# A change to a kernel

A Trainium2 kernel in Tile. Each change is traced through the code before it is run; then its result is given, and at the end why.

## The inputs

The reference program's inputs, by name, type and shape:

~~~text
L0_attn_x: float32 [8, 1024, 256]
L0_attn_w_qkv: float32 [768, 256]
L0_attn_w_proj: float32 [256, 256]
L0_attn_b_proj: float32 [256]
L0_ffn_gate_w: float32 [16, 256]
L0_ffn_gate_b: float32 [16]
L0_ffn_We1: float32 [16, 256, 128]
L0_ffn_be1: float32 [16, 128]
L0_ffn_We2: float32 [16, 128, 256]
L0_ffn_be2: float32 [16, 256]
L0_ffn_We3: float32 [16, 256, 128]
L0_ffn_be3: float32 [16, 128]
L0_ffn_ws1: float32 [256, 256]
L0_ffn_bs1: float32 [256]
L0_ffn_ws2: float32 [256, 256]
L0_ffn_bs2: float32 [256]
L0_ffn_ws3: float32 [256, 256]
L0_ffn_bs3: float32 [256]
~~~

## The kernel

This version passes the check below. Parts that the changes do not touch are left out, as marked.

~~~python
from contextlib import ExitStack
from functools import partial
import concourse.bass as bass
import concourse.tile as tile
from concourse import mybir
from concourse.ap import dram_disjoint_views
from concourse.masks import make_identity
from concourse._compat import with_exitstack
F32 = mybir.dt.float32
I32 = mybir.dt.int32
BF16 = mybir.dt.bfloat16
U32 = mybir.dt.uint32
AF = mybir.ActivationFunctionType
ALU = mybir.AluOpType
AX = mybir.AxisListType
PSUM = bass.MemoryType.PSUM
P = 128
BIG = 3.0e38
LN_EPS = 1e-5
ATTN_EPS = 1.1920928955078125e-07
@with_exitstack
def macaron_kernel(
# ... lines 23 to 39 left out
):
    nc = tc.nc
    B, N, D = x.shape
    E = wexp.shape[1]
    WROW = wexp.shape[2]
    HD = 16
    H = D // HD
    NT = N // P
    NC = D // P
    NS = ws1.shape[1] // P
    TB = 512
    TPB = TB // P
    NB = N // TB
    NG = 4
    EPG = E // NG
    T = B * N
    K = 2
    RB = 256
    NR = RB // P
    CAP = T + P
    DR = D + 8
    SKIP = 1 << 24
    HT = TPB
    VL = 8
    N1 = ((T - N) * K - E * (RB - 1)) // RB // VL * VL
    N2 = -(-((K * T - E) // P + E - NR * N1) // VL) * VL
    NBLK = N1 + N2 // NR
    NBH = -(-max(N1, N2 + 1) // VL) * VL
    MB = T // P
    USUAL = (K * T) // RB + E // NR // 2 + 1
    GC = P // HT
    const = ctx.enter_context(tc.tile_pool(name="const", bufs=1))
    wp = ctx.enter_context(tc.tile_pool(name="weights", bufs=1))
    xpool = ctx.enter_context(tc.tile_pool(name="xres", bufs=4))
    big = ctx.enter_context(tc.tile_pool(name="big", bufs=3))
    mid = ctx.enter_context(tc.tile_pool(name="mid", bufs=3))
    rp = ctx.enter_context(tc.tile_pool(name="route", bufs=1))
    ps_h = ctx.enter_context(tc.tile_pool(name="ps_h", bufs=2, space=PSUM))
    ps_y = ctx.enter_context(tc.tile_pool(name="ps_y", bufs=2, space=PSUM))
    ps_m = ctx.enter_context(tc.tile_pool(name="ps_m", bufs=2, space=PSUM))
    x_v = x.rearrange("b (p j) d -> b p j d", p=P)
    out_v = out.rearrange("b (p j) d -> b p j d", p=P)
    xs_d = tc.dram_tile([E * CAP + RB, DR], F32, name="xs_d")
    xs_views = dram_disjoint_views(xs_d, B * NT * K + E + 2)
    ys_d = tc.dram_tile([K * T, D], F32, name="ys_d")
# ... lines 85 to 88 left out
    def load_x(b, src, pieces=1):
        xt = xpool.tile([P, NT, D], F32, tag="x", name=f"x_{b}")
        n = NT // pieces
        for i in range(pieces):
            nc.sync.dma_start(
                out=xt[:, i * n : (i + 1) * n, :], in_=src[:, i * n : (i + 1) * n, :]
            )
        return xt
    xs = {0: load_x(0, x_v[0], 4)}
    ws1_sb = wp.tile([P, NC, NS * P], F32, name="ws1_sb")
    ws3_sb = wp.tile([P, NC, NS * P], F32, name="ws3_sb")
    ws2_sb = wp.tile([P, NS, D], F32, name="ws2_sb")
    nc.sync.dma_start(out=ws1_sb[:], in_=ws1.rearrange("(c p) i -> p c i", p=P))
    nc.sync.dma_start(out=ws3_sb[:], in_=ws3.rearrange("(c p) i -> p c i", p=P))
    gwT = wp.tile([P, NC, GC], F32, name="gwT")
    nc.vector.memset(gwT[:], 0.0)
    nc.sync.dma_start(out=gwT[:, :, 0:E], in_=gate_wT.rearrange("(c p) e -> p c e", p=P))
    bc = const.tile([P, 2 * NS], F32, name="bc")
# ... lines 107 to 109 left out
    gb = const.tile([P, E], F32, name="gb")
    nc.sync.dma_start(out=gb[:], in_=gate_b.partition_broadcast(P))
    hb2 = const.tile([P, D], F32, name="hb2")
    nc.sync.dma_start(out=hb2[:], in_=bs2.partition_broadcast(P))
    nc.vector.tensor_scalar(hb2[:], hb2[:], 0.5, None, ALU.mult)
    bpj = const.tile([P, D], F32, name="bpj")
    nc.sync.dma_start(out=bpj[:], in_=b_proj.partition_broadcast(P))
    wall = wp.tile([P, E, WROW], F32, name="wall")
    wqk_sb = wp.tile([P, NC, 2 * D], F32, name="wqk_sb")
    wv_sb = wp.tile([P, NC, D], F32, name="wv_sb")
    wproj_sb = wp.tile([P, NC, D], F32, name="wproj_sb")
    HALF = TPB * D
    E_KEPT = E - -(-8 * HALF // WROW)
    def lent(i, name):
        o = E_KEPT * WROW + i * HALF
        return wall.rearrange("p e w -> p (e w)")[:, o : o + HALF]
    def load_experts(lo):
        for g in range(4):
            es = slice(lo + g * (E - lo) // 4, lo + (g + 1) * (E - lo) // 4)
            nc.sync.dma_start(out=wall[:, es, :], in_=wexp[:, es, :])
    def load_late_weights():
        load_experts(0)
        nc.sync.dma_start(out=wqk_sb[:], in_=w_qkT.rearrange("(c p) f -> p c f", p=P))
        nc.sync.dma_start(out=wv_sb[:], in_=w_v.rearrange("(c p) f -> p c f", p=P))
        nc.sync.dma_start(out=wproj_sb[:], in_=w_projT.rearrange("(c p) f -> p c f", p=P))
    ident = const.tile([P, P], F32, name="ident")
    make_identity(nc, ident[:])
    eps_ln = const.tile([P, 1], F32, name="eps_ln")
    nc.gpsimd.memset(eps_ln[:], LN_EPS)
    early = rp.tile([P, 1], F32, tag="rstd", name="early", bufs=2)
    nc.scalar.activation(early[:], eps_ln[:], AF.Sqrt)
    def ramp(n, first, step, name):
        t = const.tile([P, n], F32, name=name)
        nc.gpsimd.iota(
            t[:], pattern=[[step, n]], base=first, channel_multiplier=0,
            allow_small_or_imprecise_dtypes=True,
        )
        return t
    rev = ramp(E, E, -1, "rev")
    eoff = ramp(E, 0, CAP, "eoff")
    iblk = ramp(NBH, 0, 1, "iblk")
    gm1 = ramp(NG, -1, 1, "gm1")
    before = const.tile([P, NG, NG], F32, name="before")
    nc.gpsimd.memset(before[:], 1.0)
    nc.gpsimd.affine_select(
        out=before[:], in_=before[:], pattern=[[-1, NG], [1, NG]],
        compare_op=ALU.is_gt, fill=0.0, base=0, channel_multiplier=0,
    )
    headmask = const.tile([P, P // HD, HD], F32, name="headmask")
    nc.gpsimd.memset(headmask[:], 1.0)
    nc.gpsimd.affine_select(
        out=headmask[:], in_=headmask[:], pattern=[[-HD, P // HD], [0, HD]],
        compare_op=ALU.is_ge, fill=0.0, base=0, channel_multiplier=1,
    )
    nc.gpsimd.affine_select(
        out=headmask[:], in_=headmask[:], pattern=[[HD, P // HD], [0, HD]],
        compare_op=ALU.is_ge, fill=0.0, base=HD - 1, channel_multiplier=-1,
    )
    mask2d = headmask.rearrange("p h d -> p (h d)")
    ones = const.tile([P, P], F32, name="ones")
    nc.gpsimd.memset(ones[:], 1.0)
    ones_c = const.tile([P, P], BF16, name="ones_c")
    nc.gpsimd.memset(ones_c[:], 1.0)
    nlow = const.tile([P, P], BF16, name="nlow")
    nc.gpsimd.memset(nlow[:], -1.0)
    nc.gpsimd.affine_select(
        out=nlow[:], in_=nlow[:], pattern=[[-1, P]], compare_op=ALU.is_ge, fill=0.0,
        base=0, channel_multiplier=1,
    )
    scanm = const.tile([P, E, NT], BF16, name="scanm")
    nc.gpsimd.memset(scanm[:], 1.0)
    nc.gpsimd.memset(scanm[:, :, 0:1], 0.0)
    NXT, NXT_KEPT = 6, 2
    shared_room = {}
    def room(name):
        if "pool" in shared_room:
            shared_room.pop("ctx").close()
        shared_room["ctx"] = ExitStack()
        shared_room["pool"] = shared_room["ctx"].enter_context(
            tc.tile_pool(name=name, bufs=1, reuse_waits="tile")
        )
        shared_room["turn"] = 0
    def half(tag, shape, name, dtype=F32):
        if tag == "xnT":
            n = shared_room["turn"] % NXT
            shared_room["turn"] += 1
            if n < NXT - NXT_KEPT:
                return shared_room["pool"].tile(
                    shape, dtype, tag=tag, name=name, bufs=NXT - NXT_KEPT
                )
            return big.tile(shape, dtype, tag=tag, name=name, bufs=NXT_KEPT)
        return big.tile(shape, dtype, tag=tag, name=name, bufs={"xn": 8, "k": 2}[tag])
    def biases(which):
        room(f"biases{which}")
        b2 = shared_room["pool"].tile([P, E, D], F32, tag="b2", name=f"b2_{which}", bufs=1)
        for g in range(4):
            es = slice(g * E // 4, (g + 1) * E // 4)
            nc.sync.dma_start(out=b2[:, es, :], in_=be2[es, :].partition_broadcast(P))
        shared_room["turn"] = NXT - NXT_KEPT
        return b2
# ... lines 210 to 212 left out
    def layernorm(xt, name, res, width, parts=1):
        n = NT // parts
        for part in range(parts):
            mv = rp.tile([P, n, 2], F32, tag="mv", name=f"mv_{name}_{part}", bufs=2)
            for t in range(n):
                st = rp.tile([P, 6], F32, tag="st", name=f"st_{name}_{part}_{t}", bufs=4)
# ... lines 219 to 222 left out
            rstd = rp.tile([P, n], F32, tag="rstd", name=f"rstd_{name}_{part}", bufs=2)
            nc.scalar.activation(rstd[:], mv[:, :, 1], AF.Sqrt, bias=eps_ln[:])
            nc.vector.reciprocal(rstd[:], rstd[:])
            nmr = rp.tile([P, n], F32, tag="nmr", name=f"nmr_{name}_{part}", bufs=2)
            nc.vector.scalar_tensor_tensor(
                nmr[:], mv[:, :, 0], -1.0, rstd[:], ALU.mult, ALU.mult
            )
            for i in range(n):
                h, t = divmod(part * n + i, HT)
                if t == 0:
                    res.append(half("xn", [P, HT, width], f"xn_{name}_{h}"))
                    if width == D + 1:
                        nc.gpsimd.memset(res[h][:, :, D : D + 1], 1.0)
                nc.scalar.activation(
                    res[h][:, t, 0:D], xt[:, part * n + i, :], AF.Identity,
# ... lines 238 to 241 left out
    def transposed(xns, name, res, places=None):
        for nb, xn in enumerate(xns):
            xnT = places[nb] if places else half("xnT", [P, NC, TB], f"xnT_{name}_{nb}")
            for c in range(NC):
                pt = ps_m.tile([P, TPB, P], F32, tag="m", name=f"pt_{name}_{nb}_{c}")
                for t in range(TPB):
                    nc.tensor.transpose(
                        pt[:, t, :], xn[:, t, c * P : (c + 1) * P], ident[:]
                    )
                nc.scalar.copy(xnT[:, c, :], pt.rearrange("p t n -> p (t n)"))
            res.append(xnT)
            yield
    def tile_of(halves, c, j):
        return halves[j // HT][:, c, (j % HT) * P : (j % HT + 1) * P]
    def pick_first_max(vals, n, name, oh):
        mx = rp.tile([P, NT], F32, tag="mx", name=f"mx_{name}")
        nc.vector.tensor_reduce(mx[:], vals, axis=AX.X, op=ALU.max)
        nc.vector.tensor_tensor(
            oh, vals, mx[:].unsqueeze(2).to_broadcast([P, NT, n]), ALU.is_equal
        )
        nc.vector.tensor_tensor(
            oh, oh, rev[:, E - n : E].unsqueeze(1).to_broadcast([P, NT, n]), ALU.mult
        )
        nc.vector.tensor_reduce(mx[:], oh, axis=AX.X, op=ALU.max)
        nc.vector.tensor_tensor(
            oh, oh, mx[:].unsqueeze(2).to_broadcast([P, NT, n]), ALU.is_equal
        )
    def layernorm_both(xt, name, res):
        for h in range(NB):
            res.append(half("xn", [P, HT, DR], f"xn_{name}_{h}"))
        tiles = [(xt[:, j, :], res[j // HT][:, j % HT, 0:D]) for j in range(NT)]
        mv = rp.tile([P, HT, 2], F32, tag="mv", name=f"mv_{name}", bufs=2)
        sums = rp.tile([P, HT, 2], F32, tag="mv", name=f"sums_{name}", bufs=2)
        rstd = rp.tile([P, NT], F32, tag="rstd", name=f"rstd_{name}", bufs=2)
        nmr = rp.tile([P, NT], F32, tag="nmr", name=f"nmr_{name}", bufs=2)
        one, two = slice(0, HT), slice(HT, NT)
        for t in range(HT):
            st = rp.tile([P, 6], F32, tag="st", name=f"st_{name}_{t}", bufs=4)
            nc.vector.bn_stats(out=st[:], in_=tiles[t][0])
            nc.vector.bn_aggr(out=mv[:, t, :], in_=st[:])
            x_, xn = tiles[HT + t]
            nc.scalar.activation(xn, x_, AF.Identity, accum_out=sums[:, t, 0:1])
            if t % 2:
                yield
        nc.vector.tensor_scalar(nmr[:, two], sums[:, :, 0], -1.0 / D, None, ALU.mult)
        for t in range(HT):
            x_, xn = tiles[HT + t]
            nc.scalar.activation(
                xn, x_, AF.Square, bias=nmr[:, HT + t : HT + t + 1],
                accum_out=sums[:, t, 1:2],
            )
            if t % 2:
                yield
        nc.scalar.activation(rstd[:, one], mv[:, :, 1], AF.Sqrt, bias=eps_ln[:])
        nc.scalar.activation(
            rstd[:, two], sums[:, :, 1], AF.Sqrt, bias=eps_ln[:], scale=1.0 / D
        )
        nc.vector.reciprocal(rstd[:], rstd[:])
        nc.vector.scalar_tensor_tensor(
            nmr[:, one], mv[:, :, 0], -1.0, rstd[:, one], ALU.mult, ALU.mult
        )
        nc.vector.tensor_tensor(nmr[:, two], nmr[:, two], rstd[:, two], ALU.mult)
        for j, (x_, xn) in enumerate(tiles):
            nc.scalar.activation(
                xn, x_, AF.Identity, bias=nmr[:, j : j + 1], scale=rstd[:, j : j + 1]
            )
            if j % HT == HT - 1:
                yield
    def new_base(which):
        base = rp.tile([P, E], F32, tag="base", name=f"base_{which}", bufs=2)
        nc.gpsimd.tensor_copy(base[:], eoff[:])
        return base
    def route(base, which, b, xns, xnT, fine=False):
        name = f"{which}_{b}"
        pgT = ps_m.tile([P, NB, P], F32, tag="m", name=f"pgT_{name}")
        for nb in range(NB):
            for c in range(NC):
                for t in range(HT):
                    g = slice(t * GC, (t + 1) * GC)
                    nc.tensor.matmul(
                        pgT[g, nb, :], gwT[:, c, :], xnT[nb][:, c, t * P : (t + 1) * P],
                        start=(c == 0), stop=(c == NC - 1), tile_position=(0, t * GC),
                    )
        gT = mid.tile([P, NB, P], F32, tag="hb", name=f"gT_{name}", bufs=3)
        nc.scalar.copy(gT[:], pgT[:])
        yield
        pgs = ps_m.tile([P, NT, GC], F32, tag="m", name=f"pg_{name}")
        for nb in range(NB):
            nc.tensor.transpose(
                pgs[:, nb * HT : (nb + 1) * HT, :].rearrange("p t e -> p (t e)"),
                gT[:, nb, :], ident[:],
            )
        pg = pgs[:, :, 0:E]
        sm = rp.tile([P, NT], F32, tag="sm", name=f"sm_{name}")
        pr = rp.tile([P, NT, E], F32, tag="pr", name=f"pr_{name}")
        nc.vector.tensor_reduce(sm[:], pg, axis=AX.X, op=ALU.max)
        nc.vector.tensor_tensor(
            pr[:], pg, sm[:].unsqueeze(2).to_broadcast([P, NT, E]), ALU.subtract
        )
        nc.scalar.activation(pr[:], pr[:], AF.Exp)
        nc.vector.tensor_reduce(sm[:], pr[:], axis=AX.X, op=ALU.add)
        nc.vector.reciprocal(sm[:], sm[:])
        nc.vector.tensor_tensor(
            pr[:], pr[:], sm[:].unsqueeze(2).to_broadcast([P, NT, E]), ALU.mult
        )
        yield
        sc = rp.tile([P, NT, E], F32, tag="sc", name=f"sc_{name}")
        nc.vector.tensor_tensor(
            sc[:], pr[:], gb[:].unsqueeze(1).to_broadcast([P, NT, E]), ALU.add
        )
        pairs = sc.rearrange("p j (q two) -> p (j q) two", two=2)
        npair = NT * E // 2
        hi = rp.tile([P, npair], F32, tag="hi", name=f"hi_{name}")
        lo = rp.tile([P, npair], F32, tag="lo", name=f"lo_{name}")
        nc.vector.tensor_tensor(hi[:], pairs[:, :, 0], pairs[:, :, 1], ALU.max)
        nc.vector.tensor_tensor(lo[:], pairs[:, :, 0], pairs[:, :, 1], ALU.min)
        hv = hi.rearrange("p (g two) -> p g two", two=2)
        lv = lo.rearrange("p (g two) -> p g two", two=2)
        gs = rp.tile([P, NT, NG], F32, tag="gs", name=f"gs_{name}")
        g2 = rp.tile([P, NT * NG], F32, tag="g2", name=f"g2_{name}")
        l2 = rp.tile([P, NT * NG], F32, tag="l2", name=f"l2_{name}")
        gsv = gs.rearrange("p j g -> p (j g)")
        nc.vector.tensor_tensor(l2[:], lv[:, :, 0], lv[:, :, 1], ALU.max)
        nc.vector.tensor_tensor(g2[:], hv[:, :, 0], hv[:, :, 1], ALU.min)
        nc.vector.tensor_tensor(g2[:], g2[:], l2[:], ALU.max)
        nc.vector.tensor_tensor(gsv, hv[:, :, 0], hv[:, :, 1], ALU.max)
        nc.vector.tensor_tensor(gsv, gsv, g2[:], ALU.add)
        yield
        cg = rp.tile([P, NT, NG, NG], F32, tag="cum", name=f"cg_{name}")
        nc.vector.tensor_tensor(
            cg[:], gs[:].unsqueeze(3).to_broadcast([P, NT, NG, NG]),
            gs[:].unsqueeze(2).to_broadcast([P, NT, NG, NG]), ALU.is_ge,
        )
        nc.vector.tensor_tensor(
            cg[:], cg[:], before[:].unsqueeze(1).to_broadcast([P, NT, NG, NG]), ALU.mult
        )
        won = rp.tile([P, NT, NG], F32, tag="won", name=f"won_{name}")
        lost = rp.tile([P, NT, NG], F32, tag="lost", name=f"lost_{name}")
        nc.vector.tensor_reduce(lost[:], cg.rearrange("p j a g -> p j g a"), axis=AX.X, op=ALU.add)
        nc.vector.tensor_reduce(won[:], cg[:], axis=AX.X, op=ALU.add)
        nc.vector.tensor_tensor(lost[:], lost[:], won[:], ALU.subtract)
        nc.vector.tensor_tensor(
            lost[:], lost[:], gm1[:].unsqueeze(1).to_broadcast([P, NT, NG]), ALU.is_ge
        )
        scv = sc.rearrange("p j (g e) -> p (j g) e", e=EPG)
        nc.vector.scalar_tensor_tensor(
            scv,
            lost.rearrange("p j g -> p (j g)").unsqueeze(2).to_broadcast([P, NT * NG, EPG]),
            -BIG, scv, ALU.mult, ALU.add,
        )
        yield
        oh = rp.tile([P, NT, K, E], F32, tag="oh", name=f"oh_{name}")
        rest = rp.tile([P, NT, E], F32, tag="sel", name=f"rest_{name}")
        pick_first_max(sc[:], E, f"{name}a", oh[:, :, 0, :])
        nc.vector.scalar_tensor_tensor(rest[:], oh[:, :, 0, :], -BIG, sc[:], ALU.mult, ALU.add)
        yield
        pick_first_max(rest[:], E, f"{name}b", oh[:, :, 1, :])
        sel = rp.tile([P, E, NT], BF16, tag="sel", name=f"sel_{name}")
        cum = rp.tile([P, E, NT], BF16, tag="cum", name=f"cum_{name}")
# ... lines 401 to 403 left out
        nc.vector.tensor_tensor_scan(
            cum.rearrange("p e j -> p (e j)"), scanm.rearrange("p e j -> p (e j)"),
            sel.rearrange("p e j -> p (e j)"), 0.0, ALU.mult, ALU.add,
        )
        if fine:
            yield
        pr_ = ps_m.tile([P, E * NT + E], F32, tag="m", name=f"prk_{name}")
        nc.tensor.matmul(
            pr_[:, 0 : E * NT], nlow[:], sel.rearrange("p e j -> p (e j)"),
            start=True, stop=False,
        )
        nc.tensor.matmul(
            pr_[:, 0 : E * NT], ones_c[:], cum.rearrange("p e j -> p (e j)"),
            start=False, stop=True,
        )
        nc.tensor.matmul(
            pr_[:, E * NT : E * NT + E], ones_c[:], cum[:, :, NT - 1], start=True, stop=True
        )
        yield
        tmp2 = rp.tile([P, NT, K, E], F32, tag="tmp", name=f"tmpw_{name}")
        nc.vector.tensor_tensor(
            tmp2[:], oh[:], pr[:].unsqueeze(2).to_broadcast([P, NT, K, E]), ALU.mult
        )
        cw = rp.tile([P, NT, K], F32, tag="cw", name=f"cw_{name}", bufs=2)
        nc.vector.tensor_reduce(cw[:], tmp2[:], axis=AX.X, op=ALU.add)
        rk = rp.tile([P, E, NT], F32, tag="sc", name=f"rk_{name}")
        nc.vector.tensor_tensor(
            rk[:], pr_[:, 0 : E * NT].rearrange("p (e j) -> p e j", j=NT),
            base[:].unsqueeze(2).to_broadcast([P, E, NT]), ALU.add,
        )
        nc.vector.tensor_tensor(base[:], base[:], pr_[:, E * NT : E * NT + E], ALU.add)
        tmp = rp.tile([P, NT, K, E], F32, tag="tmp", name=f"tmp_{name}")
        nc.vector.tensor_tensor(
            tmp[:], oh[:],
            rk.rearrange("p e j -> p j e").unsqueeze(2).to_broadcast([P, NT, K, E]),
            ALU.mult,
        )
        row = rp.tile([P, NT, K], F32, tag="row", name=f"row_{name}")
        nc.vector.tensor_reduce(row[:], tmp[:], axis=AX.X, op=ALU.add)
        rowi = rp.tile([P, NT, K], I32, tag="rowi", name=f"rowi_{name}", bufs=2)
        nc.vector.tensor_copy(rowi[:], row[:])
        yield
        for k in range(K):
            for nb in range(NB):
                xn = xns[nb]
                js = slice(nb * HT, (nb + 1) * HT)
                nc.gpsimd.iota(
                    xn[:, :, D:DR], pattern=[[1, HT], [0, DR - D]],
                    base=k * T + b * N + nb * HT, channel_multiplier=NT,
                    allow_small_or_imprecise_dtypes=True,
                )
                nc.gpsimd.tensor_scalar(
                    xn[:, :, D + 1 : D + 2], cw[:, js, k : k + 1], 0.5, None, ALU.mult
                )
                for t in range(HT):
                    j = nb * HT + t
                    v = xs_views[(b * NT + j) * K + k]
                    nc.gpsimd.indirect_dma_start(
                        out=v[:, :],
                        out_offset=bass.IndirectOffsetOnAxis(
                            ap=rowi[:, j, k : k + 1], axis=0
                        ),
                        in_=xn[:, t, :], in_offset=None,
                    )
                    if fine:
                        yield
                if not fine:
                    yield
    def counts(base, name, unit):
        cnt = rp.tile([1, E], F32, tag="cnt", name=f"cnt_{name}", bufs=2)
        nc.vector.tensor_tensor(cnt[:], base[0:1, :], eoff[0:1, :], ALU.subtract)
        nc.vector.tensor_scalar(cnt[:], cnt[:], 1.0 / unit, None, ALU.mult)
        return cnt
    def whole(cnt, name, op):
        more = half("xn", [1, E, MB], f"more_{name}")
        nc.vector.tensor_tensor(
            more[:], cnt[:].unsqueeze(2).to_broadcast([1, E, MB]),
            iblk[0:1, 0:MB].unsqueeze(1).to_broadcast([1, E, MB]), op,
        )
        nblk = rp.tile([1, E], F32, tag="nb", name=f"nb_{name}")
        nc.vector.tensor_reduce(nblk[:], more[:], axis=AX.X, op=ALU.add)
        return nblk
    def listed(nblk, off, name, res, unit):
        end = rp.tile([1, E], F32, tag="end", name=f"end_{name}")
        nc.vector.tensor_tensor_scan(end[:], ones[0:1, 0:E], nblk[:], 0.0, ALU.mult, ALU.add)
        after = half("xn", [1, NBH, E], f"after_{name}", BF16)
        nc.vector.tensor_tensor(
            after[:], iblk[0:1, :].unsqueeze(2).to_broadcast([1, NBH, E]),
            end[:].unsqueeze(1).to_broadcast([1, NBH, E]), ALU.is_ge,
        )
        lists = half("xn", [1, 3, NBH], f"lists_{name}")
        ev, rv, ok = (lists[:, i, :] for i in range(3))
        nc.vector.tensor_reduce(ev, after[:], axis=AX.X, op=ALU.add)
        yield
        step = nblk
        if off is not None:
            step = rp.tile([1, E], F32, tag="step", name=f"step_{name}")
# ... lines 501 to 504 left out
        nc.vector.tensor_tensor(
            after[:], after[:], step[:].unsqueeze(1).to_broadcast([1, NBH, E]), ALU.mult
        )
        nc.vector.tensor_reduce(rv, after[:], axis=AX.X, op=ALU.add)
        yield
        nc.vector.tensor_scalar(ok, ev, float(E), float(unit), ALU.is_lt, ALU.mult)
        nc.vector.tensor_tensor(rv, iblk[0:1, :], rv, ALU.subtract)
        if off is not None:
            nc.vector.tensor_tensor(
                rv, rv, off[:, 0:1].to_broadcast([1, NBH]), ALU.add
            )
        nc.vector.tensor_tensor(rv, rv, ok, ALU.mult)
        nc.vector.scalar_tensor_tensor(rv, ev, float(CAP), rv, ALU.mult, ALU.add)
        if off is not None:
            nc.vector.tensor_copy(rv[:, N2 : N2 + 1], end[:, E - 1 : E])
        rmap = rp.tile([1, NBH], I32, tag="rmap", name=f"rmap_{name}", bufs=2)
        nc.vector.tensor_copy(rmap[:], rv)
        nc.vector.tensor_scalar(ev, ev, float(E - 1), None, ALU.min)
        emap = rp.tile([1, NBH], I32, tag="emap", name=f"emap_{name}", bufs=2)
        nc.vector.tensor_copy(emap[:], ev)
        res.append((emap, rmap))
        yield
    def first_map(base, which):
        name = f"{which}a"
        cnt = counts(base, name, RB)
        nc.vector.tensor_scalar(cnt[:], cnt[:], -1.0, None, ALU.add)
        nblk = whole(cnt, name, ALU.is_ge)
        maps = []
        for _ in listed(nblk, None, name, maps, RB):
            pass
        end = rp.tile([1, E], F32, tag="done", name=f"done_{name}", bufs=2)
        nc.vector.tensor_tensor_scan(end[:], ones[0:1, 0:E], nblk[:], 0.0, ALU.mult, ALU.add)
        nc.vector.tensor_tensor(end[:], end[:], nblk[:], ALU.subtract)
        nc.vector.tensor_scalar(end[:], end[:], -1.0, float(N1), ALU.mult, ALU.add)
        nc.vector.tensor_scalar(end[:], end[:], 0.0, None, ALU.max)
        nc.vector.tensor_tensor(end[:], end[:], nblk[:], ALU.min)
        nc.vector.tensor_scalar(end[:], end[:], float(NR), None, ALU.mult)
        fill = half("xn", [P, DR], f"fill_{which}")
        nc.gpsimd.memset(fill[:], 0.0)
        nc.gpsimd.memset(fill[:, D : D + 1], float(SKIP))
        return maps, end, fill
    def second_map(base, which, maps, done):
        name = f"{which}b"
        last = rp.tile([1, E], I32, tag="last", name=f"last_{which}")
        nc.vector.tensor_copy(last[:], base[0:1, :])
        nblk = whole(counts(base, name, P), name, ALU.is_gt)
        nc.vector.tensor_tensor(nblk[:], nblk[:], done[:], ALU.subtract)
        yield last
        yield from listed(nblk, done, name, maps, P)
    def fill_up(last, fill):
        v = xs_views[B * NT * K + E]
        nc.sync.dma_start(out=v[E * CAP : E * CAP + P, :], in_=fill[:])
        for e in range(E):
            if e % VL == 0:
                _, lv = nc.values_load_multi_w_load_instructions(
                    last[0:1, e : e + VL], engines=[mybir.EngineType.SP],
                    min_val=0, max_val=E * CAP - P,
                    skip_runtime_bounds_check_because="counts of rows are at most all tokens",
                )
            v = xs_views[B * NT * K + e]
# ... lines 565 to 567 left out
    ROUTED = 8
    EARLY = 12
    def behind(routing, base, which, maps, done, fill):
        other = second_map(base, which, maps, done)
        last = next(other)
        yield
        fills = fill_up(last, fill)
        live = True
        while live:
            live = False
            for g in (routing, other, fills):
                if next(g, StopIteration) is not StopIteration:
                    live = True
                    yield
    def blocks(maps, which, routing, steps, between, tail):
        ENG = mybir.EngineType
        W2 = 2 * NC * P + 2
        evals, rvals = {}, {}
        xg, wc, at, xgT, hh = {}, {}, {}, {}, {}
        b2 = biases(which) if which == 0 else None
        def values(i):
            n, lst = (NR, 1) if i >= N1 else (1, 0)
# ... lines 590 to 605 left out
        def begins(i):
            return i % VL == 0 if i < N1 else (i - N1) % (VL // NR) == 0
        def rows(i):
            xg[i] = mid.tile([P, NR, DR], F32, tag="u1", name=f"xg_{which}_{i}", bufs=4)
            if i < N1:
                src = xs_views[B * NT * K + E + 1] if i else xs_d
                nc.sync.dma_start(
                    out=xg[i][:],
                    in_=src[bass.ds(rvals[i][0], RB), :].rearrange("(p s) d -> p s d", s=NR),
                )
                return
            for s in range(NR):
                nc.sync.dma_start(
                    out=xg[i][:, s, :], in_=xs_d[bass.ds(rvals[i][s], P), :]
                )
        def weights(i):
            if i < N1:
                wc[i] = big.tile([P, 1, W2], F32, tag="wc", name=f"wc_{which}_{i}", bufs=3)
            else:
                wc[i] = half("xn", [P, NR, W2], f"wc_{which}_{i}")
            for s, e in enumerate(evals[i]):
                copy = nc.scalar.copy if s else nc.vector.tensor_copy
                copy(wc[i][:, s : s + 1, :], wall[:, bass.ds(e, 1), 0:W2])
        def transpose(i):
            pt = ps_m.tile([P, NC, RB], F32, tag="m", name=f"pxg_{which}_{i}")
            for s in range(NR):
                for c in range(NC):
                    nc.tensor.transpose(
                        pt[:, c, s * P : (s + 1) * P], xg[i][:, s, c * P : (c + 1) * P],
                        ident[:],
                    )
            xgT[i] = mid.tile([P, NC, RB], F32, tag="u2", name=f"xgT_{which}_{i}", bufs=4)
            nc.scalar.copy(xgT[i][:], pt[:])
            at[i] = mid.tile([P, NR, 2], F32, tag="at", name=f"at_{which}_{i}", bufs=8)
            nc.vector.tensor_copy(at[i][:, :, 0:1].bitcast(I32), xg[i][:, :, D : D + 1])
            nc.vector.tensor_copy(at[i][:, :, 1:2], xg[i][:, :, D + 1 : D + 2])
            xg.pop(i)
        def first(i):
            p1 = ps_h.tile([P, RB], F32, tag="p1", name=f"q1_{which}_{i}")
            p3 = ps_h.tile([P, RB], F32, tag="p3", name=f"q3_{which}_{i}")
            w, t = wc.pop(i), xgT.pop(i)
            n = RB // len(evals[i])
            parts = [(s, slice(s * n, (s + 1) * n)) for s in range(RB // n)]
            for pt_, o in ((p1, 0), (p3, NC * P)):
                for s, cs in parts:
                    for c in range(NC):
                        nc.tensor.matmul(
                            pt_[:, cs], w[:, s, o + c * P : o + (c + 1) * P], t[:, c, cs],
                            start=(c == 0), stop=(c == NC - 1),
                        )
            h = mid.tile([P, RB], F32, tag="hb", name=f"hb_{which}_{i}", bufs=3)
            for s, cs in parts:
                nc.scalar.activation(h[:, cs], p1[:, cs], AF.Silu, bias=w[:, s, W2 - 2 : W2 - 1])
                nc.vector.scalar_tensor_tensor(
                    h[:, cs], p3[:, cs], w[:, s, W2 - 1 : W2], h[:, cs], ALU.add, ALU.mult
                )
            hh[i] = h
        def second(i):
            py = ps_y.tile([P, NR, D], F32, tag="y", name=f"qy_{which}_{i}")
            yo = mid.tile([P, NR, D], F32, tag="u3", name=f"yo_{which}_{i}", bufs=4)
            h, a = hh.pop(i), at.pop(i)
            w2s = [wall[:, bass.ds(e, 1), W2 : W2 + D] for e in evals[i]]
            b2c = []
            rest = mid.tile([P, NR], F32, tag="rest", name=f"rest_{which}_{i}", bufs=2)
            for s, e in enumerate(evals[i]):
                copy = nc.scalar.copy if s else nc.vector.tensor_copy
                b2c.append(
                    mid.tile([P, 1, D], F32, tag="ksb", name=f"b2c_{which}_{i}_{s}", bufs=2)
                )
                copy(b2c[s][:], b2[:, bass.ds(e, 1), :])
            for s in range(NR):
                nc.tensor.matmul(
                    py[:, s : s + 1, :], h[:, s * P : (s + 1) * P], w2s[s % len(w2s)],
                    start=True, stop=True,
                )
            for s in range(NR):
# ... lines 682 to 685 left out
                )
                nc.gpsimd.indirect_dma_start(
                    out=ys_views[i * NR + s][:, :],
                    out_offset=bass.IndirectOffsetOnAxis(
                        ap=a[:, s, 0:1].bitcast(I32), axis=0
                    ),
                    in_=yo[:, s, :], in_offset=None,
                    bounds_check=K * T - 1, oob_is_err=False,
                )
        AHEAD = 5
        TURNED = 2
        BEHIND = 2
        def pipeline(lo, hi):
# ... lines 699 to 710 left out
            if hi < lo + AHEAD:
                transpose(lo)
            if b2 is None:
                b2 = biases(which)
            weights(lo)
            weights(lo + 1)
            transpose(lo + 1)
            for i in range(lo, hi + BEHIND):
# ... lines 719 to 729 left out
                if i >= lo + BEHIND:
                    second(i - BEHIND)
                if lo == 0 and i <= hi:
                    next(steps, None)
                    for act in between.get(i, ()):
                        act()
        with tc.manual_schedule():
            pipeline(0, USUAL)
            _, (mv,) = nc.values_load_multi_w_load_instructions(
                maps[1][1][0:1, N2 : N2 + 1],
                engines=[ENG.SP, ENG.DVE, ENG.PE, ENG.Activation, ENG.Pool],
                min_val=0, max_val=N2,
                skip_runtime_bounds_check_because="there are at most so many half blocks",
            )
            tail()
            with tc.If(mv > (USUAL - N1) * NR):
                pipeline(USUAL, NBLK)
    def hidden(xnT, s, h, name):
        p1 = ps_h.tile([P, TB], F32, tag="p1", name=f"p1_{name}_{s}")
        p3 = ps_h.tile([P, TB], F32, tag="p3", name=f"p3_{name}_{s}")
# ... lines 750 to 756 left out
        nc.vector.scalar_tensor_tensor(
            h[:], p3[:], bc[:, NS + s : NS + s + 1], h[:], ALU.add, ALU.mult
        )
    def add_bias(xh):
        nc.vector.tensor_tensor(
            xh, xh, hb2[:].unsqueeze(1).to_broadcast([P, HT, D]), ALU.add
        )
    def outputs(xh, hs, name):
        for t0 in range(0, TPB, 2):
            py = ps_y.tile([P, 2, D], F32, tag="y", name=f"py_{name}_{t0}")
# ... lines 767 to 772 left out
            nc.vector.scalar_tensor_tensor(
                xh[:, t0 : t0 + 2, :], py[:], 0.5, xh[:, t0 : t0 + 2, :], ALU.mult, ALU.add
            )
            yield
    def spare(name):
        return big.tile([P, TB], F32, tag="wc", name=name, bufs=3)
    def half_of(xt, nb):
        return xt[:, nb * HT : (nb + 1) * HT, :]
    def shared_units(xt, xnT, name, late_bias=False):
        for nb in range(NB):
# ... lines 783 to 786 left out
            for s in range(NS):
                if late_bias and nb == 0:
                    hs.append(spare(f"hs_{name}_{nb}_{s}"))
                else:
                    hs.append(
                        mid.tile([P, TB], F32, tag="u2", name=f"hs_{name}_{nb}_{s}", bufs=4)
# ... lines 793 to 798 left out
    def combine(which, b, xt):
        for j in range(0, NT, 2):
            for k in range(K):
                y = mid.tile([P, 2, D], F32, tag="u1", name=f"y_{which}_{b}_{j}_{k}", bufs=4)
                nc.sync.dma_start(out=y[:], in_=ys_v[k, b, :, j : j + 2, :])
                nc.vector.tensor_tensor(
                    xt[:, j : j + 2, :], xt[:, j : j + 2, :], y[:], ALU.add
                )
            yield
    def attention_k(b, axn, axnT):
# ... lines 809 to 812 left out
        pgs = [
            ps_h.tile([P, D + 1], F32, tag="p3", name=f"pgs_{b}_{c}") for c in range(NC)
        ]
        for j in range(NT):
# ... lines 817 to 819 left out
            pk = ps_h.tile([P, 2, D], F32, tag="p1", name=f"pk_{b}_{j}")
# ... lines 821 to 833 left out
        gk = big.tile([P, NC, D + 1], F32, tag="wc", name=f"gk_{b}", bufs=3)
# ... lines 835 to 838 left out
    def attention_q(b, xt):
# ... lines 840 to 843 left out
        dg = mid.tile([P, NC, P], F32, tag="hb", name=f"dg_{b}", bufs=3)
        for c in range(NC):
            nc.vector.tensor_scalar(
                dg[:, c, :], ident[:], gk[:, c, D : D + 1], None, ALU.mult
            )
        pks = ps_y.tile([P, D], F32, tag="y", name=f"pks_{b}")
        for c in range(NC):
            nc.tensor.matmul(
                pks[:, c * P : (c + 1) * P], ones[:], dg[:, c, :], start=True, stop=True
            )
        ksb = mid.tile([P, D], F32, tag="ksb", name=f"ksb_{b}", bufs=2)
        nc.scalar.copy(ksb[:], pks[:])
        pgt = ps_m.tile([P, NC, D], F32, tag="m", name=f"pgt_{b}")
# ... lines 857 to 861 left out
        gs = big.tile([P, NC, D], F32, tag="wc", name=f"gsum_{b}", bufs=3)
# ... lines 863 to 865 left out
        for nb in range(NB):
            den = rp.tile([P, HT, H], F32, tag="den", name=f"den_{b}_{nb}", bufs=1)
            qk = lent(2 * NB + nb, "qk").rearrange("p (j d) -> p j d", d=D)
            nc.vector.tensor_tensor(
                qk, qh[nb], ksb[:].unsqueeze(1).to_broadcast([P, HT, D]), ALU.mult
            )
            nc.vector.tensor_reduce(
                den[:], qk.rearrange("p j (h d) -> p j h d", d=HD), axis=AX.X, op=ALU.add
            )
            nc.vector.tensor_scalar(den[:], den[:], ATTN_EPS, None, ALU.add)
            nc.vector.reciprocal(den[:], den[:])
            qv = qh[nb].rearrange("p j (h d) -> p j h d", d=HD)
            nc.vector.tensor_tensor(
                qv, qv, den[:].unsqueeze(3).to_broadcast([P, HT, H, HD]), ALU.mult
            )
            yield
        cm = mid.tile([P, NC, P], F32, tag="hb", name=f"cm_{b}", bufs=3)
        for c2 in range(NC):
            pcx = ps_y.tile([P, P], F32, tag="y", name=f"pcx_{b}_{c2}")
            for c in range(NC):
# ... lines 886 to 888 left out
                )
            nc.vector.tensor_tensor(cm[:, c2, :], pcx[:], mask2d, ALU.mult)
        mm = big.tile([P, NC, D], F32, tag="wc", name=f"mm_{b}", bufs=3)
        for c2 in range(NC):
            pm = ps_y.tile([P, D], F32, tag="y", name=f"pm_{b}_{c2}")
            nc.tensor.matmul(pm[:], cm[:, c2, :], wproj_sb[:, c2, :], start=True, stop=True)
            nc.scalar.copy(mm[:, c2, :], pm[:])
        yield
# ... lines 897 to 900 left out
        for j in range(0, NT, 2):
            pp = ps_y.tile([P, 2, D], F32, tag="y", name=f"pp_{b}_{j}")
# ... lines 903 to 910 left out
    def part(gen, n):
        for _ in range(n):
            next(gen, None)
            yield
    def run(*gens):
        live = [g for g in gens if g is not None]
        while live:
            for g in list(live):
                if next(g, StopIteration) is StopIteration:
                    live.remove(g)
    def weave(many, few):
        run(many and groups(many, 5), few and groups(few, 2))
    def groups(gen, n):
        live = True
        while live:
            for _ in range(n):
                live = live and next(gen, StopIteration) is not StopIteration
            if live:
                yield
    xns, xnTs = {}, {}
    def normed(which, b):
        xns[b], xnTs[b] = [], []
        parts = NT // 2 if (which, b) == (0, 0) else 1
        if which or b == 0:
            yield from layernorm(xs[b], f"f{which}_{b}", xns[b], DR, parts)
        else:
            yield from layernorm_both(xs[b], f"f{which}_{b}", xns[b])
        yield from transposed(xns[b], f"f{which}_{b}", xnTs[b])
    LATE = 3
    base = new_base(0)
    begun = {}
    def routed(b):
        yield from normed(0, b)
        if b == B - 1:
            begun["maps"] = first_map(base, 0)
        routing = route(base, 0, b, xns.pop(b), xnTs[b], b == B - 1)
        if b == B - 1:
            begun["routing"] = routing
            routing = part(routing, ROUTED)
        yield from routing
    def all_shared():
        for s in range(B - 1):
            yield from shared_units(xs[s], xnTs.pop(s), f"s0_{s}")
            if s < B - LATE:
                nc.sync.dma_start(out=xk_d[s][:], in_=xs.pop(s)[:])
    UNITS = NB * (NS + TPB // 2)
    work = all_shared()
    for r in range(B + 1):
# ... lines 959 to 962 left out
        n = 0 if r == 0 else UNITS // 2 if r == 1 else UNITS if r < B else 2 * UNITS
        weave(routed(r) if r < B else None, part(work, n))
    maps, done, fill = begun["maps"]
    last = begun["routing"]
    steps = behind(last, base, 0, maps, done, fill)
    tc.no_sync_barrier()
    def park(b, j):
        nc.sync.dma_start(out=xk_d[b][:, j : j + 1, :], in_=xs[b][:, j : j + 1, :])
    def fetch(b, j):
        if j == 0:
            xs[b] = xpool.tile([P, NT, D], F32, tag="x", name=f"xf_{b}")
        nc.sync.dma_start(out=xs[b][:, j : j + 1, :], in_=xk_d[b][:, j : j + 1, :])
    def by_block(acts):
        res = {}
        for i, a in enumerate(acts):
            res.setdefault(VL + i * (USUAL - 2 * VL) // len(acts), []).append(a)
        return res
    def steps_of(gen, n):
        for _ in range(n):
            next(gen)
# ... lines 983 to 987 left out
    s = B - 1
    late = shared_units(xs[s], xnTs.pop(s), f"s0_{s}", True)
    blocks(maps, 0, last, steps, by_block(moves), partial(steps_of, late, NS))
    for b in range(B - LATE, B - 1):
        xs.pop(b)
    tc.no_sync_barrier()
    room("rows1")
    base = new_base(1)
    axns, products, last = {}, {}, []
    def begin(b):
        axns[b] = ([], [])
        adds = combine(0, b, xs[b])
        norm = layernorm(xs[b], f"a{b}", axns[b][0], D + 1, NT // 2 if b == 0 else 1)
        for _ in adds:
            yield
            if b == 0:
                next(norm)
        yield from norm
        yield from transposed(axns[b][0], f"a{b}", axns[b][1])
    def finish(b):
# ... lines 1008 to 1014 left out
        if b == B - 1:
            last.extend(first_map(base, 1))
        routing = route(base, 1, b, xns.pop(b), xnTs[b], b == B - 1)
        if b == B - 1:
            last.append(routing)
            routing = part(routing, ROUTED)
        yield from routing
    for r in range(B + 3):
        s = r - 4
        run(
            late if r == 0 else None,
            finish(r - 3) if r >= 3 else None,
            attention_q(r - 2, xs[r - 2]) if 2 <= r <= B + 1 else None,
            begin(r) if r < B else None,
            shared_units(xs[s], xnTs.pop(s), f"s1_{s}") if s >= B - LATE else None,
        )
        if 1 <= r <= B:
# ... lines 1032 to 1042 left out
    NH = len(own)
# ... lines 1044 to 1046 left out
    def reload_part(b, nb, c):
        if c == 0:
            xnTs[b].append(half("xnT", [P, NC, TB], f"xnTr_{b}_{nb}"))
        nc.sync.dma_start(out=xnTs[b][nb][:, c, :], in_=xt_d[b][nb][:, c, :])
    def fetch_half(b, nb, t):
        if t == 0:
            xh[b, nb] = half("k", [P, HT, D], f"xf_{b}_{nb}")
        j = nb * HT + t
        nc.sync.dma_start(out=xh[b, nb][:, t : t + 1, :], in_=xk_d[b][:, j : j + 1, :])
    def halves(b):
        for nb in range(NB):
            xh[b, nb] = half_of(xs[b], nb)
    def first(h, s):
        if s == 0:
            hs[h] = []
        b, nb = own[h]
        name = f"hs_s1_{h}_{s}"
        hs[h].append(mid.tile([P, TB], F32, tag="u1", name=name, bufs=4) if h else spare(name))
        hidden(xnTs[b][nb], s, hs[h][s], f"s1_{h}")
    def first_half():
        for s in range(NS):
            first(0, s)
# ... lines 1069 to 1071 left out
        partial(reload_part, 0, nb, c) for nb in range(NB) for c in range(NC)
    ]
    maps, done, fill, routing = last
    blocks(
        maps, 1, routing, behind(routing, base, 1, maps, done, fill), by_block(moves), first_half
    )
    waiting = [(b, nb) for b in range(B - LATE, B) for nb in range(NB)]
# ... lines 1079 to 1083 left out
    def load_ys(u):
        b, nb = order[u]
        for k in range(K):
            ys[u, k] = half("xn", [P, HT, D], f"y_1_{u}_{k}")
            nc.sync.dma_start(
                out=ys[u, k][:], in_=ys_v[k, b, :, nb * HT : (nb + 1) * HT, :]
            )
    def store(key, what):
        left[key].discard(what)
        if left[key]:
            return
        b, nb = key
        if key != own[-1]:
            nc.gpsimd.dma_start(out=half_of(out_v[b], nb), in_=xh[key][:])
        if b >= B - LATE and nb == NB - 1 and todo:
            n = todo.pop(0)
            xs[n] = load_x(n, xk_d[n])
            halves(n)
    def add_ys(u):
        x_ = xh[order[u]]
        for k in range(K):
            nc.vector.tensor_tensor(x_[:], x_[:], ys.pop((u, k))[:], ALU.add)
        if u + 4 < len(order):
            load_ys(u + 4)
        store(order[u], "y")
    def reload(b):
        for nb in range(NB):
            for c in range(NC):
                reload_part(b, nb, c)
    room("rows2")
    AT_HAND = NXT // NB
    with tc.manual_schedule():
# ... lines 1116 to 1125 left out
        for h in range(NH):
# ... lines 1127 to 1129 left out
            for s in range(max(NS, len(adds))):
                if h + 1 < NH and s < NS:
                    first(h + 1, s)
                for a in adds[s : s + 1]:
                    add_ys(a)
            b, nb = own[h]
            if nb == NB - 1 and b + AT_HAND < B - LATE:
                reload(b + AT_HAND)
            add_bias(xh[b, nb][:])
            for i, _ in enumerate(outputs(xh[b, nb], hs.pop(h), f"s1_{h}")):
                if h == NH - 1:
                    js = slice(nb * HT + 2 * i, nb * HT + 2 * i + 2)
                    nc.sync.dma_start(
                        out=out_v[b][:, js, :], in_=xh[b, nb][:, 2 * i : 2 * i + 2, :]
                    )
            store(own[h], "s")
        assert u == len(order) and not any(left.values())
_SHAPE = (8, 1024, 256)
def kernel(**inputs):
# ... lines 1149 to 1153 left out
    E, NS = f("be1").shape[0], f("bs1").shape[0] // P
    D = f("We1").shape[1]
# ... lines 1156 to 1162 left out
        axis=2,
# ... lines 1164 to 1184 left out
    for name, v in given.items():
        v = _np.ascontiguousarray(v)
        arrays[f"in_{name}_dram"] = v
        args.append(
            nc.dram_tensor(
# ... lines 1190 to 1192 left out
    args.append(nc.dram_tensor("out_0_dram", _SHAPE, F32, kind="ExternalOutput").ap())
# ... lines 1194 to 1198 left out
~~~

## The check

Each version is built for the chip and then run in the instruction-level simulator with its race detector on. The run must end, and the outputs must be finite and agree with the reference within bounds. A version can fail by a data race, a semaphore race, a deadlock, NaN or inf, wrong values, a read of memory that it has not written, or a refusal by the build. The simulator fills memory that was never written with NaN and refuses most reads of bytes that still belong to an earlier tile. Tile gives a tile its slot at its first write; tiles of one tag take their slots in the order in which the code first writes them, while other ready work may be reordered; a deadlock over slots is found when the kernel is built.

## Change 1, to the kernel above

~~~diff
--- before.py
+++ after.py
@@ -311,6 +311,11 @@
         base = rp.tile([P, E], F32, tag="base", name=f"base_{which}", bufs=2)
         nc.gpsimd.tensor_copy(base[:], eoff[:])
         return base
+    place = const.tile([P, NT, K], F32, name="place")
+    nc.gpsimd.iota(
+        place[:], pattern=[[1, NT], [T, K]], base=0, channel_multiplier=NT,
+        allow_small_or_imprecise_dtypes=True,
+    )
     def route(base, which, b, xns, xnT, fine=False):
         name = f"{which}_{b}"
         pgT = ps_m.tile([P, NB, P], F32, tag="m", name=f"pgT_{name}")
@@ -358,7 +363,7 @@
         hv = hi.rearrange("p (g two) -> p g two", two=2)
         lv = lo.rearrange("p (g two) -> p g two", two=2)
         gs = rp.tile([P, NT, NG], F32, tag="gs", name=f"gs_{name}")
-        g2 = rp.tile([P, NT * NG], F32, tag="g2", name=f"g2_{name}")
+        g2 = rp.tile([P, NT * NG], F32, tag="won", name=f"g2_{name}")
         l2 = rp.tile([P, NT * NG], F32, tag="l2", name=f"l2_{name}")
         gsv = gs.rearrange("p j g -> p (j g)")
         nc.vector.tensor_tensor(l2[:], lv[:, :, 0], lv[:, :, 1], ALU.max)
@@ -424,8 +429,9 @@
         nc.vector.tensor_tensor(
             tmp2[:], oh[:], pr[:].unsqueeze(2).to_broadcast([P, NT, K, E]), ALU.mult
         )
-        cw = rp.tile([P, NT, K], F32, tag="cw", name=f"cw_{name}", bufs=2)
-        nc.vector.tensor_reduce(cw[:], tmp2[:], axis=AX.X, op=ALU.add)
+        cw = rp.tile([P, NT, K, 2], F32, tag="cw", name=f"cw_{name}", bufs=2)
+        nc.vector.tensor_scalar(cw[:, :, :, 0], place[:], float(b * N), None, ALU.add)
+        nc.vector.tensor_reduce(cw[:, :, :, 1], tmp2[:], axis=AX.X, op=ALU.add)
         rk = rp.tile([P, E, NT], F32, tag="sc", name=f"rk_{name}")
         nc.vector.tensor_tensor(
             rk[:], pr_[:, 0 : E * NT].rearrange("p (e j) -> p e j", j=NT),
@@ -447,14 +453,9 @@
             for nb in range(NB):
                 xn = xns[nb]
                 js = slice(nb * HT, (nb + 1) * HT)
-                nc.gpsimd.iota(
-                    xn[:, :, D:DR], pattern=[[1, HT], [0, DR - D]],
-                    base=k * T + b * N + nb * HT, channel_multiplier=NT,
-                    allow_small_or_imprecise_dtypes=True,
-                )
-                nc.gpsimd.tensor_scalar(
-                    xn[:, :, D + 1 : D + 2], cw[:, js, k : k + 1], 0.5, None, ALU.mult
-                )
+                if k == 0 and which == 0:
+                    nc.gpsimd.memset(xn[:, :, D + 2 : DR], 0.0)
+                nc.gpsimd.tensor_copy(xn[:, :, D : D + 2], cw[:, js, k, :])
                 for t in range(HT):
                     j = nb * HT + t
                     v = xs_views[(b * NT + j) * K + k]
@@ -638,7 +639,9 @@
             nc.scalar.copy(xgT[i][:], pt[:])
             at[i] = mid.tile([P, NR, 2], F32, tag="at", name=f"at_{which}_{i}", bufs=8)
             nc.vector.tensor_copy(at[i][:, :, 0:1].bitcast(I32), xg[i][:, :, D : D + 1])
-            nc.vector.tensor_copy(at[i][:, :, 1:2], xg[i][:, :, D + 1 : D + 2])
+            nc.vector.tensor_scalar(
+                at[i][:, :, 1:2], xg[i][:, :, D + 1 : D + 2], 0.5, None, ALU.mult
+            )
             xg.pop(i)
         def first(i):
             p1 = ps_h.tile([P, RB], F32, tag="p1", name=f"q1_{which}_{i}")
~~~

### Trace

1. The hunks in order.
 - `place`: a new const tile [P, NT, K] F32, written once by a GpSimd iota. With NT = 8 and K = 2 it is 64 bytes per partition.
 - `g2` moves from tag "g2" to tag "won" of pool rp, bufs=1.
 - `cw` grows to [P, NT, K, 2], tag "cw", bufs=2. Slice 0 takes the row index and slice 1 the unscaled weight.
 - In the scatter loop, the iota over `xn[:, :, D:DR]` and the scaling into column D+1 are removed. A memset of columns D+2..DR-1 guarded by `k == 0 and which == 0` and a copy of two columns come in.
 - In `transpose(i)`, the copy of column D+1 becomes a multiply by 0.5.

2. Values of `place`. The pattern `[[1, NT], [T, K]]` with channel_multiplier NT gives p*8 + j + k*8192, since T = 8*1024. Adding `float(b * N)` gives k*T + b*N + p*8 + j. The removed iota gave base k*T + b*N + nb*4, plus t, plus 8p, and j = nb*4 + t.
 First trip (b=0, k=0, p=0, j=0): 0 in both. Middle trip (b=3, k=1, p=10, j=5): 8192+3072+80+5 = 11349 in both. Last trip (b=7, k=1, p=127, j=7): 16383 in both. Every value lies below 2^24, where the Trainium skill puts the exact range of VectorE's fp32 arithmetic. The index values agree.

3. Is `place` written before its first read? The iota is traced before any `route` generator runs, and the reader is `nc.vector.tensor_scalar(cw[:, :, :, 0], place[:], ...)`. It is a tile in a bufs=1 const pool under its own name, so the dependency from GpSimd to VectorE is tracked. Both operands are SBUF and fp32, legal for their engines. Closed by the tile dependency.

4. Tag "won" with one slot. Order in one route: `g2` is written by the min, updated by the max, and last read by `nc.vector.tensor_tensor(gsv, gsv, g2[:], ALU.add)`. Only after a yield is `won` first written by `tensor_reduce(won[:], cg[:], ...)`, and it is last read in the subtraction into `lost`. The next route's `g2` follows that. Each life ends before the next first write, all on VectorE, and both tiles are 8*4*4 = 128 bytes. Can the last route, which is split by `part(routing, ROUTED)`, hold `won` open? Its eight yields are gT, pr, gs, lost, rest, the fine one, the rank matmuls and rowi, so it has left `won` behind by then. There is no slot cycle.

5. The weight. Before, column D+1 held 0.5*cw; now it holds cw, and `at[i][:, :, 1:2]` is 0.5 times it. Filler rows come from `fill`, memset to 0.0 over all DR columns, so 0.5*0 = 0 as before. The use of `a` inside `second` is partly left out, but what it receives is numerically unchanged, as halving is exact. Column D stays the index, converted to I32 as before.

6. Copy of columns D and D+1: `nc.gpsimd.tensor_copy(xn[:, :, D : D + 2], cw[:, js, k, :])`. Input shape is [P, 4, 2], output is [P, 4, 2], fp32 in SBUF. For k=1 it overwrites columns that the k=0 scatters read; the tile dependency makes it wait for them, as the old iota had to. For the last k=1 trip the order is the same. This closes.

7. Who writes columns D+2..DR-1, which is 258..263 with D = 256 and DR = 264? The scatter reads `in_=xn[:, t, :]`, all 264 columns. Formerly the iota wrote D:DR for every k and nb, in both layers. Now only the memset does, and only if `which == 0`.
 For which=0, b=0, k=0, nb=0 and nb=1, the memset covers all four t of each half before the first scatter. For k=1 those same tiles still hold the zeros. For the last b the same happens when its routing, split by `part(routing, ROUTED)`, is continued. Layer 0 is therefore complete.

8. Layer 1. `finish(b)` calls `route(base, 1, b, xns.pop(b), ...)`, so `which` is 1 and the memset never runs. Does its `xn` perhaps keep the tile of layer 0? `xns.pop(b)` was taken in `routed(b)`, so the entry must be refilled; the refill in `finish` is partly left out. `normed` is the only printed writer of `xns[b]`. Its branch `if which or b == 0` with width DR runs `layernorm`, which does `res.append(half("xn", [P, HT, width], ...))`, a fresh tile in the 8-slot "xn" tag.

9. What does that fresh tile get? `if width == D + 1:` is false for 264, so no memset of column D. The activation writes `res[h][:, t, 0:D]`. The lines after it are left out, but the printed head is an activation call whose output is 0:D. Then the route copies columns D and D+1. Columns 258..263 of every row get no write under the new tile on any printed line.

10. Could zeros from layer 0 carry over in the slot? The tag has served in between for `wc` tiles ([P, NR, W2]), `after`, `lists`, `fill` and the `axn` halves of width D+1 = 257, so the byte positions differ. Even if equal bytes remained, they would belong to an earlier tile, and the stated check refuses such a read. That later code uses only columns 0..D+1 of `xg` does not help, because the scatter DMA itself reads the bytes.

11. Remaining place: space. Pool rp loses a 128-byte tag and gains 64 bytes in each of two cw slots; const gains a 64-byte tile before padding. The growth is small, and the full total cannot be formed from the printed lines.

12. Weighing. Index, weight, tag sharing and copy ordering all hold, and layer 0 should run correctly. In layer 1 the first scatter, for b=0, k=0, nb=0, t=0, reads columns 258..263 of a tile that never wrote them. This does not depend on schedule. The expected failure is the refused read of stale or unwritten bytes. The remaining doubt is an unseen write in the omitted lines of `finish` or `layernorm`.

Verdict before the run: it reads memory that it has not written, or goes out of bounds (chance of passing: 4 in 100).

### Result

The version read memory that it had not written, or went out of bounds.

~~~text
RuntimeError: Attempt to read data for sbuf tensor xn_f1_0_0_6771 (id: 1124) accessed memory that's potentially conflicting with
  - wc_0_63_5487 (line 201, id: 906)
~~~

## Trying a fix

Steps 7 to 10 found this fault. The message's `xn_f1_0_0` is the layer 1 tile of b=0, half 0, and `wc_0_63` is layer 0's weight tile of block 63, whose bytes still lie under columns 258 to 263. A repair must write those columns in layer 1 too.

~~~diff
--- before.py
+++ after.py
@@ -454,5 +454,5 @@
                 xn = xns[nb]
                 js = slice(nb * HT, (nb + 1) * HT)
-                if k == 0 and which == 0:
+                if k == 0:
                     nc.gpsimd.memset(xn[:, :, D + 2 : DR], 0.0)
                 nc.gpsimd.tensor_copy(xn[:, :, D : D + 2], cw[:, js, k, :])
~~~

Each route now clears columns D+2 to DR-1 of both halves once, before the first scatter of k=0, and k=1 reuses the same tiles. The columns written are a subset of those the removed iota wrote, on the same engine, so no new slot or cycle arises. What remains is a second fault hidden in layer 1: the unscaled weight or the `cw` layout, both of which step 5 and step 6 close, and the space total. Chance of passing: 93 in 100.

The patched version passed the check.

The run confirms that the unwritten columns were the only fault the check saw; the patched version was not run on a chip. The patch cures the unwritten read. It gives up only what the layer guard saved: 16 memset calls in layer 1, two halves for each of the 8 values of `b`. The words "before the first scatter of k=0" hold for each half by itself: in the code, half 1 is cleared after the k=0 scatters of half 0. Not all of "columns 258 to 263" lies under `wc_0_63`: it holds 1028 elements, and for t = 3 they are elements 1050 to 1055.

## Why change 1 failed

The rule that decides is the check's own: most reads of bytes that still belong to an earlier tile are refused, whether or not later code uses them. Before the change, the iota over `xn[:, :, D:DR]` ran for every k and half in both layers, so each fresh tile was complete before its scatter. That the scatter is the reading instruction is likely; the message does not name it.

On a chip only the checker objects, as far as printed lines show: the stale columns would travel to `xs_d` and back into `xg`, whose printed uses stop at column D + 1. Not run.

The trace in hindsight. The verdict before the run was right, and by the true cause. Steps 7 to 9 decided it.

Step 10 is false in "for `wc` tiles ([P, NR, W2]), `after`, `lists`, `fill` and the `axn` halves of width D+1 = 257, so the byte positions differ": `fill` is [P, DR], the same 264-column row from the slot's start. The conclusion stands without it.

Steps 8 and 9 rested on left-out lines of `finish` and `layernorm`; the tile name `xn_f1_0_0_6771` settles that layer 1 uses a fresh tile, and the refusal settles that no unseen line had written the bytes read. The pass of the patched version bears out steps 2 to 6 within the check.

To carry over. When a full-width fill is split into narrower writes or put under a guard, check for each fresh pool tile that every column the later DMA reads is written under that tile, even columns nobody uses.
